# A change to a kernel

A Trainium2 kernel in raw Bass. Each change is traced through the code before it is run; then its result is given, and at the end why.

## The inputs

From the reference program:

~~~python
kernel_name = 'mk_conv_seq_d2_conv_nhwc384_r4_8acd6d'
~~~

The reference program's inputs, by name, type and shape:

~~~text
x: float32 [16, 16, 16, 96]
L0_conv_n1_g: float32 [96]
L0_conv_n1_b: float32 [96]
L0_conv_w_in: float32 [96, 192]
L0_conv_b_in: float32 [192]
L0_conv_k_conv: float32 [3, 3, 1, 192]
L0_conv_on_g: float32 [192]
L0_conv_on_b: float32 [192]
L0_conv_w_out: float32 [192, 96]
L0_conv_b_out: float32 [96]
L0_conv_n2_g: float32 [96]
L0_conv_n2_b: float32 [96]
L0_conv_w1: float32 [96, 384]
L0_conv_b1: float32 [384]
L0_conv_w2: float32 [384, 96]
L0_conv_b2: float32 [96]
L1_conv_norm1_scale: float32 [96]
L1_conv_norm1_bias: float32 [96]
L1_conv_Wu: float32 [96, 96]
L1_conv_bu: float32 [96]
L1_conv_Wg: float32 [96, 96]
L1_conv_bg: float32 [96]
L1_conv_A: float32 [96, 96]
L1_conv_norm2_scale: float32 [96]
L1_conv_norm2_bias: float32 [96]
L1_conv_mlp_w1: float32 [96, 384]
L1_conv_mlp_b1: float32 [384]
L1_conv_mlp_w2: float32 [384, 96]
L1_conv_mlp_b2: float32 [96]
~~~

## The kernel

This version passes the check below. Parts that the changes do not touch are left out, as marked.

~~~python
from contextlib import ExitStack
import concourse.bass as bass
from concourse import mybir
F32 = mybir.dt.float32
F32R = mybir.dt.float32r
ALU = mybir.AluOpType
ACT = mybir.ActivationFunctionType
IMAGES, SIDE, D = 16, 16, 96
INNER, HIDDEN, STEPS = 2 * D, 4 * D, 8
DECAY, GAIN = 0.6, 0.4
P = 128
TOKENS = SIDE * SIDE
TILES = IMAGES // 2
TILE = 2 * TOKENS
CHUNKS = TILE // P
HB = INNER - P
HJ = HIDDEN // P
ROW = SIDE + 2
IMG = (SIDE + 1) * ROW
BANK = 512
AT_A = BANK - IMG
AT_B = ROW + 2
TAPS = [(dy, dx) for dy in (-1, 0, 1) for dx in (-1, 0, 1)]
# ... lines 24 to 26 left out
T_BANK = 0
V_BANK = 6
# ... lines 29 to 31 left out
WO_COPIES = 5
L1_COPIES = 8
L1_HIGH = 4
COLS = (["n1_g", "n1_b", "b_inA", "b_inB"] + [f"kA{t}" for t in range(9)] + [f"kB{t}" for t in range(9)]
        + ["on_gA", "on_gB", "on_bA", "on_bB", "n2_g", "n2_b", "b1_0", "b1_1", "b1_2",
# ... lines 37 to 43 stand in the diff
def peeled(i, k):
    return isinstance(i, int) and i == k
def is_last(t):
    return peeled(t, TILES - 1)
def wait(engine, sem, count):
    if not isinstance(count, int) or count > 0:
        engine.wait_ge(sem, count)
def build(nc, x, cols_d, rows_d, w0_d, w1_d, mix_d, ident_d, out):
    x_d = x.rearrange("(t i p) f -> t p i f", i=2, p=P)
    out_d = out.rearrange("(t i p) f -> t p i f", i=2, p=P)
    with ExitStack() as ctx:
        def sb(name, cols, dt=F32, rows=P):
            return ctx.enter_context(nc.sbuf_tensor(name, [rows, cols], dt))
# ... lines 57 to 60 left out
        bank = {b: ctx.enter_context(nc.psum_tensor(f"bank{b}", [P, 512], F32)) for b in (0, 1, 4, 5)}
        bank[2], bank[3] = pA[:, 0:BANK], pA[:, BANK:2 * BANK]
        bank[6], bank[7] = pM[:, 0:BANK], pM[:, BANK:2 * BANK]
        pB = bank[1]
        cols = sb("cols", len(COLS))
        rows = sb("rows", 3 * D)
        w0 = sb("w0", 1248)
        w1 = sb("w1", 960)
        mix = sb("mix", 2 * TOKENS)
# ... lines 70 to 75 stand in the diff
            ("wi_h", 384), ("w1_h", 384), ("m1_h", 384), ("ug_h", 2 * D)))
        wi_l, w1_l, m1_l, ug_l = (sb(n, c, F32R) for n, c in (
            ("wi_l", 384), ("w1_l", 384), ("m1_l", 384), ("ug_l", 2 * D)))
        woA_f, woB_f = sb("woA_f", D), sb("woB_f", D)
        woA, woBB = sb("woA", D), sb("woBB", 2 * D)
        woB0, woB1 = woBB[:, 0:D], woBB[:, D:2 * D]
        a_half, lhs_ug, lhs_m1 = sb("a_half", D), sb("lhs_ug", D), sb("lhs_m1", D)
        bias = sb("bias", 16)
        brow, brow_p, wo_mean = sb("brow", D), sb("brow_p", D), sb("wo_mean", D)
        B = {n: bias[:, k:k + 1] for k, n in enumerate(
            ["b1_0", "b1_1", "b1_2", "m1_0", "m1_1", "m1_2", "u", "g", "u_neg_half", "g_half"])}
        def col(name, n=P):
            k = COLS.index(name)
            return cols[0:n, k:k + 1]
        x_all = sb("x_all", TILES * CHUNKS * D)
        st1, var1, rs1 = sb("st1", 12), sb("var1", 4), sb("rs1", 4)
# ... lines 92 to 100 left out
        cA = [sb(f"cA{k}", (2 * SIDE + 1) * SIDE) for k in range(2)]
        cB = [sb(f"cB{k}", TOKENS) for k in range(2)]
        local = sb("local", 2 * 2 * INNER)
        mixed = sb("mixed", 2 * 2 * INNER)
        mcA, mcB = sb("mcA", TILE), sb("mcB", TOKENS)
        xb, x2 = sb("xb", CHUNKS * D), sb("x2", CHUNKS * D)
        hid = sb("hid", HJ * TILE)
# ... lines 108 to 110 left out
        x4, x4b, y = sb("x4", CHUNKS * D), sb("x4b", CHUNKS * D), sb("y", CHUNKS * D)
        hid1 = sb("hid1", HJ * TILE)
        s = {n: sem(n) for n in (
# ... lines 114 to 120 stand in the diff
            "bn2_step", "var2_ready", "ln2_step", "xn2_ready", "x2b_ready", "tr2_done", "x2_split", "x2_lo",
            "hid_psum", "gelu_done", "w2_done", "x3_ready",
            "bn3_step", "var3_ready", "ln3_step", "xn3_ready", "tr3_done", "x3_split", "x3_lo", "gu_psum",
# ... lines 124 to 129 left out
        def half(h):
            return slice(h * TOKENS, (h + 1) * TOKENS)
        def rec(k, h):
            return bank[REC_BANK[2 * h + k % 2]][0:D, 0:TOKENS]
        def run(engine, body0, body1, turn, head=lambda i: None):
            for i in range(-2, 3):
                body0(i)
            for i in range(3, TILES - 2):
                body0(i)
            for i in range(TILES - 2, TILES + 1):
# ... lines 140 to 144 left out
            for i in range(3, TILES - 2):
                body1(i)
            for i in range(TILES - 2, TILES + 2):
                body1(i)
        def ln2_bank(t):
            return bank[1 if t >= TILES - 2 else 0]
        def w_out_bank(t):
            return bank[1 if t >= TILES - 1 else 0]
# ... lines 153 to 159 left out
            return v[0:D, :].rearrange("c (i p a) -> c i a p", i=2, a=2)
        def scan_psum():
# ... lines 162 to 167 stand in the diff
            shifted = (p_home(c)[:, atA:atA + (2 * SIDE + 1) * ROW], pB[:, atB:atB + SIDE * ROW])
            return [(acc[c % 2][:, :].rearrange("c (r w) -> c r w", w=SIDE),
                     src.rearrange("c (r w) -> c r w", w=ROW)[:, :, 0:SIDE])
                    for acc, src in zip((cA, cB), shifted)]
        def image(p, at):
            return p[:, at:at + SIDE * ROW].rearrange("c (r w) -> c r w", w=ROW)[:, :, 0:SIDE]
        @block.sync
        def _(sp):
# ... lines 176 to 186 left out
            sp.dma_start(w1[:, :], w1_d).then_inc(s["w1_loaded"], 16)
            for t in range(3, TILES):
                load_x(t)
            for t in range(TILES):
                sp.wait_ge(s["y_ready"], t + 1)
                sp.dma_start(out_d[t], y[:, :].rearrange("p (i f) -> p i f", i=2)).then_inc(s["y_stored"], 16)
            sp.wait_ge(s["y_stored"], 16 * TILES)
        @block.gpsimd
        def _(pool):
            pool.memset(ones[:, :], 1.0).then_inc(s["ones_set"], 1)
# ... lines 197 to 202 left out
            ones_row = ones[D:D + 1, :].unsqueeze(1).broadcast_to([1, CHUNKS, P])
            for k, (row, op) in enumerate(((xh1, ALU.mult), (xl1, ALU.subtract))):
# ... lines 205 to 210 left out
            def inverse_std(rs, var, step):
                pool.tensor_tensor(rs[:, :], var[:, :], power[:, :], ALU.pow).then_inc(step, 1)
            def minus_mean(ng, st, step):
                pool.tensor_tensor(ng[:, :], st[:, 1:12:3], minus[:, :], ALU.mult).then_inc(step, 1)
            def normalize(xn, v, ng, rs, ready):
                for k in range(CHUNKS):
                    pool.tensor_scalar(xn[:, k * D:(k + 1) * D], v[:, k * D:(k + 1) * D], ng[:, k:k + 1],
                                       rs[:, k:k + 1], ALU.add, ALU.mult).then_inc(ready, 1)
            def add_row(res, v, row, ready):
# ... lines 220 to 225 stand in the diff
                for lhs, name in ((lhs_ug, "s3"), (lhs_m1, "s4")):
                    pool.tensor_scalar(lhs[0:D, :], ident[0:D, 0:D], -1.0 / D, col(name, D), ALU.add, ALU.mult)\
                        .then_inc(s["lhs1_ready"], 1)
# ... lines 229 to 232 left out
            def setup_w_out():
                pool.wait_ge(s["wo_copied"], WO_COPIES)
                pool.wait_ge(s["rows_loaded"], 16)
                pool.tensor_tensor(brow[:, :], brow_p[:, :], rows[:, 0:D], ALU.add).then_inc(s["brow_ready"], 1)
                pool.wait_ge(s["onb_ready"], 4)
                for k, (res, v, lo, hi) in enumerate(((woA, woA_f, 0, P), (woB0, woB_f, 0, HB),
                                                      (woB1, woB_f, HB, P))):
                    wait(pool, s["wo_ready"], k)
                    pool.tensor_tensor(res[lo:hi, :], v[lo:hi, :], wo_mean[lo:hi, :], ALU.add)\
                        .then_inc(s["wo_ready"], 1)
                pool.wait_ge(s["wo_ready"], 3)
            def setup2():
                for count, low, v, high in ((3, ug_l, ug_f, ug_h), (4, m1_l, m1_f, m1_h)):
                    pool.wait_ge(s["prep_high"], count)
                    pool.tensor_tensor(low[0:D, :], v[0:D, :], high[0:D, :].bitcast(F32), ALU.subtract)\
# ... lines 248 to 253 stand in the diff
                    split_low(xl1, xc1, xh1).then_inc(s["x1_lo"], 1)
                if tile_known(g):
                    pool.wait_ge(s["x2_split"], 2 * g + 2)
                    wait(pool, s["hid_psum"], 3 * g)
# ... lines 258 to 267 stand in the diff
                    pool.wait_ge(s["varm_ready"], m + 1)
# ... lines 269 to 275 stand in the diff
                    inverse_std(rs2, var2, s["ln2_step"])
                    wait(pool, s["tr2_done"], m)
# ... lines 278 to 280 left out
                if tile_known(c):
                    pool.wait_ge(s["x_loaded"], 16 * c + 16)
                    if peeled(i, 0):
                        setup_w_out()
# ... lines 285 to 287 left out
            def ln3_std(n):
                if tile_known(n):
                    pool.wait_ge(s["var3_ready"], n + 1)
                    wait(pool, s["xn3_ready"], 4 * n)
                    inverse_std(rs3, var3, s["ln3_step"])
# ... lines 293 to 298 left out
            def head(i):
                if i == TILES - 2:
                    ln3_std(0)
                if i == TILES - 1:
                    ln3_std(1)
            def turn():
                body0(TILES + 1)
# ... lines 306 to 308 left out
            def body1(i):
                n, c, m = i + 2, i, i - 1
                if tile_known(m):
                    pool.wait_ge(s["var4_ready"], m + 1)
                    wait(pool, s["xn4_ready"], 4 * m)
                    inverse_std(rs4, var4, s["ln4_step"])
# ... lines 315 to 322 left out
        def _(act):
            act.dma_start(cols[:, :], cols_d).then_inc(s["cols_loaded"], 16)
            act.dma_start(ident[:, :], ident_d).then_inc(s["ident_loaded"], 16)
            act.dma_start(rows[:, :], rows_d.broadcast_to([P, 3 * D])).then_inc(s["rows_loaded"], 16)
            def split_high(xc, xh, src, done):
                act.activation(xc, src, ACT.Copy).then_inc(done, 1)
                act.activation(xh, src, ACT.Copy).then_inc(done, 1)
            def w0s(name, n=P):
                return w0[0:n, W0[name][0]:W0[name][1]]
            def setup_on():
                act.wait_ge(s["cols_loaded"], 16)
                act.wait_ge(s["ones_set"], 1)
                for res, name in ((onbA, "on_bA"), (onbB, "on_bB")):
                    act.activation(res[:, :], ones[:, :], ACT.Copy, scale=col(name)).then_inc(s["onb_ready"], 1)
                act.wait_ge(s["w0_loaded"], 16)
                for res, w, name in ((woA_f, "w_outA", "on_gA"), (woB_f, "w_outB", "on_gB")):
                    act.activation(res[:, :], w0s(w), ACT.Copy, scale=col(name)).then_inc(s["onb_ready"], 1)
            def setup_w1():
                act.wait_ge(s["w0_rest_loaded"], 16)
                act.activation(w1_f[0:D, :], w0s("w1", D), ACT.Copy, scale=col("n2_g", D)).then_inc(s["w1_high"], 1)
                act.wait_ge(s["w1_high"], 1)
# ... lines 344 to 354 stand in the diff
                act.activation(a_half[0:D, :], w1[0:D, W1["A"][0]:W1["A"][1]], ACT.Copy, scale=0.5)\
# ... lines 356 to 370 stand in the diff
                    act.activation(B[name][0:D], B[source][0:D], ACT.Copy, scale=scale)\
                       .then_inc(s["prep_high"], 1)
                act.activation(ug_h[0:D, :], ug_f[0:D, :], ACT.Copy).then_inc(s["prep_high"], 1)
                act.activation(m1_h[0:D, :], m1_f[0:D, :], ACT.Copy).then_inc(s["prep_high"], 1)
            def gelu0(g, banks, parts=range(HJ)):
                if 0 in parts:
                    wait(act, s["w2_done"], g)
                for j in parts:
                    act.wait_ge(s["hid_psum"], 3 * g + j + 1)
                    act.activation(hid[:, j * TILE:(j + 1) * TILE], bank[banks[j]][:, :], ACT.Gelu,
                                   bias=B[f"b1_{j}"]).then_inc(s["gelu_done"], 1)
            def split3(f):
                if tile_known(f):
# ... lines 384 to 386 left out
                    act.activation(xh3[0:D, :], bank[T_BANK][0:D, :], ACT.Copy).then_inc(s["x3_split"], 1)
            def normalize1(n):
                if not tile_known(n):
                    return
                act.wait_ge(s["ln1_step"], n + 1)
                act.wait_ge(s["x_loaded"], 16 * n + 16)
                wait(act, s["trx_done"], n)
                xt = x_tile(n)
                for k in range(CHUNKS):
                    act.activation(xn1[:, k * D:(k + 1) * D], xt[:, k * D:(k + 1) * D], ACT.Copy,
                                   scale=rs1[:, k:k + 1]).then_inc(s["xn1_ready"], 1)
            def first_taps(f, groups=(0, 1)):
                if not tile_known(f):
                    return
# ... lines 401 to 406 stand in the diff
            def body0(i):
                n, f, m, g = i + 2, i + 1, i - 1, i - 2
                if tile_known(m):
                    for k in range(2):
                        if k == 0:
                            act.wait_ge(s["cT_done"], 2 * m + 2)
                            wait(act, s["mix_done"], 2 * m)
                        act.activation(local[:, k * 384:(k + 1) * 384], bank[4 + k][:, 0:384],
# ... lines 415 to 421 stand in the diff
                    if peeled(f, 0):
# ... lines 423 to 428 stand in the diff
                    wait(act, s["hid_psum"], 3 * g)
                    split_high(xc2[0:D, :], xh2[0:D, :], ln2_bank(g)[0:D, :], s["x2_split"])
                if tile_known(m):
                    wait(act, s["mtr_done"], m)
                    wait(act, s["varm_ready"], m)
                    for a in range(2):
# ... lines 435 to 440 stand in the diff
                    act.activation(mcA[:, :], bank[4][:, :], ACT.Copy).then_inc(s["mc_ready"], 1)
                    act.activation(mcB[:, :], bank[5][:, 0:TOKENS], ACT.Copy).then_inc(s["mc_ready"], 1)
# ... lines 443 to 470 stand in the diff
            def evac_gu(c):
                if tile_known(c):
# ... lines 473 to 475 left out
                    act.activation(th[c % 2][0:D, :], bank[g_bank][0:D, :], ACT.Tanh, bias=B["g_half"][0:D],
                                   scale=0.5).then_inc(s["gu_ready"], 1)
                    act.wait_ge(s["gu_psum"], 2 * c + 2)
                    act.activation(nu[c % 2][0:D, :], bank[u_bank][0:D, :], ACT.Identity,
                                   bias=B["u_neg_half"][0:D], scale=-0.5).then_inc(s["gu_ready"], 1)
            def scale_rows(xn, v, rs, ready):
                for k in range(CHUNKS):
                    act.activation(xn[:, k * D:(k + 1) * D], v[:, k * D:(k + 1) * D], ACT.Copy,
                                   scale=rs[:, k:k + 1]).then_inc(ready, 1)
# ... lines 485 to 496 left out
            def turn():
                body0(TILES + 1)
                split3(1)
                gelu0(TILES - 1, M1_BANK)
                act.preload_act_table(ACT.Gelu_apprx_tanh)
            def body1(i):
                f, c, m, g = i + 1, i, i - 1, i - 2
                def gelu(j):
                    if tile_known(g):
# ... lines 506 to 508 left out
                        act.activation(hid1[:, j * TILE:(j + 1) * TILE], bank[M1_BANK[j]][:, :],
                                       ACT.Gelu_apprx_tanh, bias=B[f"m1_{j}"]).then_inc(s["gelu1_done"], 1)
# ... lines 511 to 517 left out
                if tile_known(m):
# ... lines 519 to 521 left out
                    act.activation(xh4[0:D, :], bank[T_BANK][0:D, :], ACT.Copy).then_inc(s["x4_split"], 1)
# ... lines 523 to 525 left out
        def _(dve):
            def pairs(v):
                return [v[:, 2 * a * D:2 * (a + 1) * D].rearrange("p (j c) -> p c j", j=2) for a in range(2)]
            def stats(st, var, sources, width, eps, step, ready, t, between=lambda a: None):
# ... lines 530 to 534 left out
                dve.tensor_scalar(var[:, :], st[:, 2:12:3], 1.0 / width, eps, ALU.mult, ALU.add).then_inc(ready, 1)
            def setup_p():
                for p in (bank[2], bank[3], pB, bank[6], bank[7]):
                    dve.memset(p[:, :], 0.0).then_inc(s["p_zero"], 1)
            def setup_lhs():
                dve.wait_ge(s["cols_loaded"], 16)
                dve.wait_ge(s["ident_loaded"], 16)
                dve.tensor_scalar(lhs_w[0:D, 0:D], ident[0:D, 0:D], -1.0 / D, col("n1_g", D),
                                  ALU.add, ALU.mult).then_inc(s["lhs_ready"], 1)
                dve.tensor_copy(lhs_w[0:D, D:D + 1], col("n1_b", D)).then_inc(s["lhs_ready"], 1)
                dve.wait_ge(s["pads_zero"], 2)
                dve.tensor_copy(lhs_bA[:, D:D + 1], col("b_inA")).then_inc(s["lhs_ready"], 1)
                dve.tensor_copy(lhs_bB[:, D:D + 1], col("b_inB")).then_inc(s["lhs_ready"], 1)
            def setup_w_in():
                dve.wait_ge(s["lhs_psum"], 1)
                dve.tensor_copy(wi_h[0:D + 1, :], bank[5][0:D + 1, 0:384]).then_inc(s["wi_ready"], 1)
                dve.wait_ge(s["wi_ready"], 1)
                dve.tensor_tensor(wi_l[0:D + 1, :], bank[5][0:D + 1, 0:384],
                                  wi_h[0:D + 1, :].bitcast(F32), ALU.subtract).then_inc(s["wi_ready"], 1)
                dve.wait_ge(s["x1_split"], 2)
# ... lines 555 to 576 left out
            def head(i):
                if i == TILES - 2:
                    ln3_stats(0)
                if i == TILES - 1:
                    ln3_stats(1)
            def body0(i):
                n, c, m, e = i + 2, i, i - 1, i - 3
                def tap(k, groups=(0, 1)):
# ... lines 585 to 595 stand in the diff
                    setup_p()
                if peeled(i, -1):
                    setup_lhs()
                    setup_w_in()
                def ln1_stats(between=lambda grp: None):
                    dve.wait_ge(s["x_loaded"], 16 * n + 16)
                    wait(dve, s["ln1_step"], n)
                    stats(st1, var1, pairs(x_tile(n)), D, EPS0, s["bn1_step"], s["var1_ready"], n, between)
                if tile_known(n) and not peeled(i, 0):
                    ln1_stats(lambda grp: tap(1, [grp]))
# ... lines 606 to 611 left out
                if peeled(i, TILES):
# ... lines 613 to 617 left out
                def mixed_stats(a):
                    if tile_known(m):
# ... lines 620 to 622 left out
                        dve.bn_stats(stm[:, 6 * a:6 * a + 6],
                                     mixed[:, a * 2 * INNER:(a + 1) * 2 * INNER].rearrange("p (j c) -> p c j", j=2))\
# ... lines 625 to 629 left out
                if tile_known(m):
                    dve.wait_ge(s["bnm_step"], 2 * m + 2)
                    dve.tensor_scalar(varm[:, :], stm[:, 2:12:3], 1.0 / INNER, EPS0, ALU.mult, ALU.add)\
# ... lines 633 to 635 left out
                if peeled(i, TILES):
                    first_h(0)
                if tile_known(m):
# ... lines 639 to 643 left out
                    for k in range(CHUNKS):
                        at = 2 * (k % 2) + k // 2
                        dve.scalar_tensor_tensor(out=x2[:, k * D:(k + 1) * D], in0=w_out_bank(m)[:, k * D:(k + 1) * D],
                                                 scalar=rsm[:, at:at + 1], in1=xb[:, k * D:(k + 1) * D],
                                                 op0=ALU.mult, op1=ALU.add).then_inc(s["x2_ready"], 1)
# ... lines 649 to 651 left out
            def step(c, k, halves=(0, 1)):
                if tile_known(c):
                    if k in (0, 2) and 0 in halves:
                        wait(dve, s["hs_step"], 2 * c - 1 + k // 2)
                    for h in halves:
                        dve.wait_ge(s["step_done"], HALF_STEPS * c + 2 * k + h + 1)
                        dve.scalar_tensor_tensor(out=moved(c, k + 1)[0:D, half(h)], in0=th[c % 2][0:D, half(h)],
                                                 scalar=1.0, in1=step_bank(k, h), op0=ALU.add, op1=ALU.mult)\
                           .then_inc(s["q_ready"], 1)
            def first_h(c):
                dve.wait_ge(s["gu_ready"], 2 * c + 2)
                wait(dve, s["h8_ready"], 2 * (c - 1))
                dve.scalar_tensor_tensor(out=hs[c % 2][0:D, :], in0=th[c % 2][0:D, :], scalar=-1.0,
                                         in1=nu[c % 2][0:D, :], op0=ALU.add, op1=ALU.mult).then_inc(s["q_ready"], 1)
# ... lines 666 to 672 left out
            def turn():
# ... lines 674 to 682 left out
                residual3(TILES - 1, bank[T_BANK])
# ... lines 684 to 719 left out
        def _(pe):
            def wc0(name, lo=0, hi=None, n=P):
                a, b = W0[name]
                return w0[0:n, a + lo:b if hi is None else a + hi]
            def wc1(name, lo=0, hi=None, n=P):
                a, b = W1[name]
                return w1[0:n, a + lo:b if hi is None else a + hi]
            def setup_w_in():
                pe.wait_ge(s["w_in_loaded"], 16)
                pe.wait_ge(s["lhs_ready"], 4)
                pe.matmul(bank[5][0:D + 1, 0:384], lhs_w[0:D, :], wc0("w_in", n=D), start=True, stop=True)
                pe.matmul(bank[5][0:D + 1, 0:P], lhs_bA[:, :], ident[:, :], start=False, stop=True,
                          skip_group_check=True)
                pe.matmul(bank[5][0:D + 1, P:P + HB], lhs_bB[0:HB, :], ident[0:HB, 0:HB], start=False, stop=True,
                          skip_group_check=True)
                pe.matmul(bank[5][0:D + 1, 3 * P - HB:3 * P], lhs_bB[0:HB, :], ident[0:HB, 0:HB], start=False,
                          stop=True, skip_group_check=True).then_inc(s["lhs_psum"], 1)
            def keep_warm(count):
                pe.wait_ge(s["ones_set"], 1)
                moving = ones[:, :].unsqueeze(1).broadcast_to([P, 2, P])
# ... lines 740 to 771 stand in the diff
                    if by_chunk is not None:
                        pe.wait_ge(by_chunk, k + 1)
                    last = pe.transpose(dst[0:D, k * P:(k + 1) * P], src[:, k * D:(k + 1) * D], ident[:, :])
                last.then_inc(done, 1)
            def three_passes(dst, wh, wl, xh, xl, first=True, last=True):
                pe.matmul(dst, wh, xh, start=first, stop=False)
                pe.matmul(dst, wh, xl, start=False, stop=False)
                return pe.matmul(dst, wl, xh, start=False, stop=last)
# ... lines 780 to 787 left out
            def mlp2(e, j, psum):
                pe.wait_ge(s["gelu_done"], 3 * e + max(j + 1, 2))
                for k in range(CHUNKS):
                    last = pe.matmul(psum[:, k * D:(k + 1) * D],
                                     hid[:, j * TILE + k * P:j * TILE + (k + 1) * P],
                                     wc0("w2", j * D, (j + 1) * D), start=(j == 0 and k == 0),
                                     stop=(j == HJ - 1), skip_group_check=True)
                if j == HJ - 1:
                    last.then_inc(s["w2_done"], 1)
            def ln3_transposes(f):
                pe.wait_ge(s["xn3_ready"], 4 * f + 4)
                if peeled(f, 0):
                    pe.wait_ge(s["x2_ready"], 4 * (TILES - 1))
                elif peeled(f, 1):
# ... lines 802 to 805 left out
            def gu(f, k):
                if k == 0:
                    pe.wait_ge(s["x3_lo"], f + 1)
# ... lines 809 to 815 stand in the diff
            def ln2_transposes(g):
                pe.wait_ge(s["xn2_ready"], 4 * g + 4)
                pe.wait_ge(s["x2_ready"], 4 * g + 4)
# ... lines 819 to 825 stand in the diff
                    if peeled(c, 0) and k == 0:
                        pe.wait_ge(s["mc_ready"], 2 * TILES)
# ... lines 828 to 833 left out
            def w_in_wait(f, n):
                if n == 0:
                    pe.wait_ge(s["x1_split"], 2 * f + 2)
                    if f == 0:
                        pe.wait_ge(s["wi_ready"], 2)
                        pe.wait_ge(s["x_rows_set"], 2)
                        pe.wait_ge(s["p_zero"], P_BANKS)
# ... lines 841 to 850 stand in the diff
                        last = pe.matmul(image(p_home(f), AT_A + im * IMG), w[0:D + 1, 0:P],
                                         x_[0:D + 1, im * TOKENS:(im + 1) * TOKENS],
# ... lines 853 to 859 stand in the diff
                                         x_[0:D + 1, im * TOKENS:(im + 1) * TOKENS],
                                         start=im == 0 and n == 0, stop=im == 1 and n == 2)
                last.then_inc(s["p_psum"], 1)
            def body0(i):
# ... lines 864 to 879 stand in the diff
                                                    acc[:, at + k * P:at + (k + 1) * P], ident[:, :])
# ... lines 881 to 900 stand in the diff
                if peeled(i, TILES):
                    ln3_transposes(0)
                if tile_known(g):
                    ln2_transposes(g)
                if tile_known(m):
# ... lines 906 to 908 left out
                    for a in range(2):
                        for k in range(2):
                            last = pe.matmul(bank[4 + a][:, 0:384],
# ... lines 912 to 923 stand in the diff
                    for im in range(2):
                        for a in range(2):
                            src = mixed[:, a * 384 + 2 * P * im:a * 384 + 2 * P * im + P]
                            k = 2 * im + a
                            pe.transpose(bank[4][:, k * P:(k + 1) * P], src, ident[:, :])
                    for a in range(2):
                        last = pe.transpose(bank[5][:, a * P:(a + 1) * P], mixed[:, a * 384 + P:a * 384 + 2 * P],
                                            ident[:, :])
                    last.then_inc(s["mtr_done"], 1)
                if peeled(i, TILES):
                    gu(0, 0)
# ... lines 935 to 945 stand in the diff
                                  start=(k == 0), stop=False, skip_group_check=True)
                    pe.wait_ge(s["mc_ready"], 2 * m + 2)
                    for a in range(2):
                        pair = w_out_bank(m)[:, 0:384].rearrange("p (i a c) -> p a i c", i=2, a=2)[:, a]
                        last = pe.matmul(pair, mcB[:, a * P:(a + 1) * P], woBB[:, :], start=False, stop=True,
                                         skip_group_check=True)
                    last.then_inc(s["wout_done"], 1)
                if mlp1_now:
                    pe.wait_ge(s["gelu_done"], 3 * g + 1)
# ... lines 955 to 963 stand in the diff
                rec_step(0, 0)
                mlp2(last - 1, 0, bank[7])
                rec_step(0, 1)
                mlp2(last - 1, 1, bank[7])
                rec_step(0, 2)
                mlp2(last - 1, 2, bank[7])
                ln2_transposes(last)
# ... lines 971 to 973 left out
                mlp1(last, 0, bank[M1_BANK[0]])
                pe.wait_ge(s["x3_ready"], last)
                mlp1(last, 1, bank[M1_BANK[1]])
                rec_step(0, 5)
                mlp1(last, 2, bank[M1_BANK[2]])
                pe.wait_ge(s["x3_lo"], 2)
                mlp2(last, 0, bank[T_BANK])
                rec_step(0, 6)
                mlp2(last, 1, bank[T_BANK])
                mlp2(last, 2, bank[T_BANK])
# ... lines 984 to 991 left out
            def body1(i):
                f, c, m, g = i + 1, i, i - 1, i - 2
                def m1(j):
                    if tile_known(g):
# ... lines 996 to 998 left out
                        elif tile_known(c):
# ... lines 1000 to 1003 left out
                def m2(j):
                    if tile_known(g):
                        pe.wait_ge(s["gelu1_done"], 3 * g + j + 1)
                        for k in range(CHUNKS):
                            last = pe.matmul(bank[V_BANK][:, k * D:(k + 1) * D],
                                             hid1[:, j * TILE + k * P:j * TILE + (k + 1) * P],
                                             wc1("m2", j * D, (j + 1) * D), start=(j == 0 and k == 0),
                                             stop=(j == HJ - 1), skip_group_check=True)
                        if j == HJ - 1:
                            last.then_inc(s["m2_done"], 1)
                m1(0)
                if tile_known(m):
                    if peeled(m, 0):
                        pe.wait_ge(s["x3_ready"], TILES)
                    else:
                        pe.wait_ge(s["x4_lo"], m)
                    for k in range(CHUNKS):
                        if k % 2 == 0:
                            pe.wait_ge(s["h8_ready"], 2 * m + 1 + k // 2)
                        last = pe.transpose(bank[T_BANK][:, k * D:(k + 1) * D], h8[0:D, k * P:(k + 1) * P],
                                            ident[0:D, 0:D])
                    last.then_inc(s["trh_done"], 1)
                m1(1)
# ... lines 1027 to 1052 left out
def kernel(**inputs):
# ... lines 1054 to 1068 left out
    taps = a["L0_conv_k_conv"].reshape(9, INNER)
# ... lines 1070 to 1083 left out
    w1 = np.zeros((P, 960), np.float32)
# ... lines 1085 to 1102 left out
~~~

## The check

Each version is built for the chip and then run in the instruction-level simulator with its race detector on. The run must end, and the outputs must be finite and agree with the reference within bounds. A version can fail by a data race, a semaphore race, a deadlock, NaN or inf, wrong values, a read of memory that it has not written, or a refusal by the build. The simulator fills memory that was never written with NaN and refuses most reads of bytes that still belong to an earlier tile. The race detector takes semaphore waits and drains, with what follows from them, as order. Queue order serves between TensorE's matmuls and transposes, except in the row-tile case below; on another engine it does not order a compute instruction's write after an earlier compute instruction's read, whatever the distance. It also counts as data races, when nothing orders them, two engines on one PSUM bank and 32-partition quadrant, reads included; two matmuls from different row tiles of one tiling mode into one bank and quadrant; and two Pool instructions in which different Q7 cores both read or both write the same 16 partitions, the cores being counted from each operand's start partition. A wait on an engine's compute instruction covers its earlier compute instructions. Most reads of SBUF or PSUM bytes last written under another tensor's name are refused, padding included.

## Change 1, to the kernel above

~~~diff
--- before.py
+++ after.py
@@ -37,7 +37,7 @@
            "s3", "c3", "bu", "bg", "s4", "c4", "m1_0", "m1_1", "m1_2"])
 W0 = {"w_in": (0, 384), "w_outA": (384, 480), "w_outB": (480, 576), "w1": (576, 960), "w2": (960, 1248)}
 W0_EARLY = 576
-WARM_UP, WARM_BETWEEN = 5, 4
+WARM_UP, TAPS_AHEAD = 5, 3
 W1 = {"Wu": (0, 96), "Wg": (96, 192), "A": (192, 288), "m1": (288, 672), "m2": (672, 960)}
 def tile_known(t):
     return not isinstance(t, int) or 0 <= t < TILES
@@ -70,6 +70,7 @@
         ident = sb("ident", P)
         ones = sb("ones", P)
         onbA, onbB = sb("onbA", P), sb("onbB", P)
+        p_first, diag = sb("p_first", AT_B + IMG + ROW + 2), sb("diag", 9 * P)
         w1_f, m1_f, ug_f = sb("w1_f", 384), sb("m1_f", 384), sb("ug_f", 2 * D)
         lhs_w, lhs_bA, lhs_bB = sb("lhs_w", D + 1), sb("lhs_bA", D + 1), sb("lhs_bB", D + 1)
         wi_h, w1_h, m1_h, ug_h = (sb(n, c, F32R) for n, c in (
@@ -114,7 +115,7 @@
             "cols_loaded", "ident_loaded", "w_in_loaded", "rows_loaded", "w0_loaded", "w0_rest_loaded", "mix_loaded",
             "w1_loaded", "ones_set", "pads_zero", "x_rows_set", "p_zero", "lhs_ready", "lhs_psum", "wi_ready",
             "onb_ready", "wo_psum", "wo_copied", "wo_ready", "brow_ready", "w1_high", "w1_low",
-            "lhs1_ready", "l1_psum", "l1_copied", "prep_high", "prep_low",
+            "lhs1_ready", "diag_ready", "first_b_psum", "first_b_ready", "l1_psum", "l1_copied", "prep_high", "prep_low",
             "x_loaded", "bn1_step", "var1_ready", "ln1_step", "xn1_ready", "trx_done", "x1_split", "x1_lo",
             "p_psum", "tap0_done", "conv_step", "cT_done", "local_ready", "mix_done", "mixed_ready",
             "bnm_step", "varm_ready", "lnm_step", "mtr_done", "mc_ready", "wout_done", "xb_ready", "x2_ready",
@@ -162,6 +163,8 @@
             return bank[0][0:D, :].rearrange("c (i a p) -> c i a p", i=2, a=2)
         def p_home(c):
             return pM if c == 1 else pA
+        def conv_count(c, k, grp):
+            return k if c == 0 else 16 * c - 8 + 2 * k - 1 + grp
         def tap_views(c, k):
             dy, dx = TAPS[k]
             atA, atB = AT_A + dy * ROW + dx, AT_B + dy * ROW + dx
@@ -220,6 +223,12 @@
                 pool.tensor_tensor(res.rearrange("p (k c) -> p k c", c=D),
                                    v.rearrange("p (k c) -> p k c", c=D),
                                    row.unsqueeze(1).broadcast_to([P, CHUNKS, D]), ALU.add).then_inc(ready, 1)
+            def setup_diag():
+                pool.wait_ge(s["cols_loaded"], 16)
+                pool.wait_ge(s["ident_loaded"], 16)
+                for k in range(9):
+                    pool.tensor_scalar(diag[:, k * P:(k + 1) * P], ident[:, :], col(f"kB{k}"), None, ALU.mult)\
+                        .then_inc(s["diag_ready"], 1)
             def setup_lhs1():
                 pool.wait_ge(s["cols_loaded"], 16)
                 pool.wait_ge(s["ident_loaded"], 16)
@@ -248,6 +257,14 @@
                         .then_inc(s["prep_low"], 1)
             def body0(i):
                 n, f, c, m, g = i + 2, i + 1, i, i - 1, i - 2
+                def ln1_std():
+                    pool.wait_ge(s["var1_ready"], n + 1)
+                    wait(pool, s["xn1_ready"], 4 * n)
+                    inverse_std(rs1, var1, s["ln1_step"])
+                if peeled(i, -1):
+                    setup_diag()
+                if peeled(i, 1):
+                    ln1_std()
                 if tile_known(f) and not peeled(f, 0):
                     pool.wait_ge(s["x1_split"], 2 * f + 2)
                     wait(pool, s["p_psum"], 2 * f)
@@ -258,10 +275,8 @@
                     split_low(xl2, xc2, xh2).then_inc(s["x2_lo"], 1)
                 if tile_known(g):
                     add_row(x_tile(g), x2[:, :], rows[:, D:2 * D], s["x2b_ready"])
-                if tile_known(n):
-                    pool.wait_ge(s["var1_ready"], n + 1)
-                    wait(pool, s["xn1_ready"], 4 * n)
-                    inverse_std(rs1, var1, s["ln1_step"])
+                if tile_known(n) and not peeled(i, 1):
+                    ln1_std()
                 if peeled(i, -1):
                     setup_lhs1()
                 if tile_known(m):
@@ -269,7 +284,7 @@
                     inverse_std(rsm, varm, s["lnm_step"])
                     if peeled(i, 1):
                         setup_w1_low()
-                    if peeled(i, 2):
+                    if peeled(i, 3):
                         setup2()
                     pool.wait_ge(s["var2_ready"], m + 1)
                     minus_mean(ng2, st2, s["ln2_step"])
@@ -344,11 +359,11 @@
                 act.activation(w1_h[0:D, :], w1_f[0:D, :], ACT.Copy).then_inc(s["w1_high"], 1)
             def setup_w_out():
                 act.wait_ge(s["wo_psum"], 1)
-                act.activation(brow_p[:, :], bank[4][:, P:P + D], ACT.Copy).then_inc(s["wo_copied"], 1)
-                act.activation(wo_mean[:, :], bank[4][:, 2 * P:2 * P + D], ACT.Copy, scale=-1.0 / INNER)\
+                act.activation(brow_p[:, :], bank[0][:, P:P + D], ACT.Copy).then_inc(s["wo_copied"], 1)
+                act.activation(wo_mean[:, :], bank[0][:, P + D:P + 2 * D], ACT.Copy, scale=-1.0 / INNER)\
                    .then_inc(s["wo_copied"], 1)
                 for j in range(HJ):
-                    act.activation(B[f"b1_{j}"], bank[4][:, j:j + 1], ACT.Identity, bias=col(f"b1_{j}"))\
+                    act.activation(B[f"b1_{j}"], bank[0][:, j:j + 1], ACT.Identity, bias=col(f"b1_{j}"))\
                        .then_inc(s["wo_copied"], 1)
             def setup1():
                 act.wait_ge(s["w1_loaded"], 16)
@@ -356,15 +371,15 @@
                    .then_inc(s["l1_copied"], 1)
                 act.wait_ge(s["l1_psum"], 1)
                 for k, name in enumerate(("u", "g")):
-                    act.activation(B[name][0:D], bank[5][0:D, 2 * D + k:2 * D + k + 1], ACT.Identity,
+                    act.activation(B[name][0:D], bank[0][0:D, HJ + k:HJ + k + 1], ACT.Identity,
                                    bias=col(f"b{name}", D)).then_inc(s["l1_copied"], 1)
                 for j in range(HJ):
-                    act.activation(B[f"m1_{j}"], bank[5][:, 2 * D + 2 + j:2 * D + 3 + j], ACT.Identity,
+                    act.activation(B[f"m1_{j}"], bank[0][:, HJ + 2 + j:HJ + 3 + j], ACT.Identity,
                                    bias=col(f"m1_{j}")).then_inc(s["l1_copied"], 1)
-                act.activation(ug_f[0:D, :], bank[5][0:D, 0:2 * D], ACT.Copy).then_inc(s["l1_copied"], 1)
+                act.activation(ug_f[0:D, :], bank[0][0:D, P + 2 * D:P + 4 * D], ACT.Copy).then_inc(s["l1_copied"], 1)
             def setup_m1():
                 act.wait_ge(s["l1_psum"], 2)
-                act.activation(m1_f[0:D, :], bank[4][0:D, 0:384], ACT.Copy).then_inc(s["l1_copied"], 1)
+                act.activation(m1_f[0:D, :], bank[7][0:D, 0:384], ACT.Copy).then_inc(s["l1_copied"], 1)
             def setup2():
                 act.wait_ge(s["l1_copied"], L1_COPIES)
                 for name, source, scale in (("u_neg_half", "u", -0.5), ("g_half", "g", 0.5)):
@@ -401,6 +416,10 @@
                 for grp in groups:
                     acc, src = tap_views(f, 0)[grp]
                     act.wait_ge(s["p_psum"], 2 * f + 1 + grp)
+                    if peeled(f, 0) and grp == 1:
+                        act.activation(p_first[:, :], pB[:, 0:p_first.shape[1]], ACT.Copy)\
+                           .then_inc(s["tap0_done"], 1)
+                        continue
                     wait(act, s["cT_done"], 2 * (f - 2) + 1 + grp)
                     act.activation(acc, src, ACT.Copy, scale=col(("kA0", "kB0")[grp]))\
                        .then_inc(s["tap0_done"], 1)
@@ -415,7 +434,7 @@
                                        ACT.Copy).then_inc(s["local_ready"], 1)
                 if peeled(i, TILES):
                     split3(0)
-                if tile_known(f):
+                def split1():
                     act.wait_ge(s["trx_done"], f + 1)
                     wait(act, s["x1_lo"], f)
                     wait(act, s["p_psum"], 2 * f)
@@ -423,6 +442,12 @@
                         act.activation(scan_order(xh1), scan_psum(), ACT.Copy).then_inc(s["x1_split"], 2)
                     else:
                         split_high(scan_order(xc1), scan_order(xh1), scan_psum(), s["x1_split"])
+                if peeled(i, 1):
+                    setup_w_out()
+                    normalize1(2)
+                    setup1()
+                elif tile_known(f):
+                    split1()
                 if tile_known(g):
                     act.wait_ge(s["tr2_done"], g + 1)
                     wait(act, s["x2_lo"], g)
@@ -435,6 +460,8 @@
                         act.wait_ge(s["mix_done"], 2 * m + a + 1)
                         act.activation(mixed[:, a * 384:(a + 1) * 384], bank[4 + a][:, 0:384],
                                        ACT.Copy).then_inc(s["mixed_ready"], 1)
+                if peeled(i, 1):
+                    split1()
                 if tile_known(m):
                     act.wait_ge(s["mtr_done"], m + 1)
                     wait(act, s["wout_done"], m)
@@ -443,28 +470,27 @@
                 first_w_in = peeled(i, -1)
                 if first_w_in:
                     first_taps(f)
-                if peeled(i, 0):
-                    setup_w_out()
-                    first_taps(f, [0])
                 if peeled(i, 1):
                     setup_w1()
                 if peeled(i, 2):
+                    setup_m1()
+                if peeled(i, 3):
                     setup2()
                 if peeled(i, TILES):
                     evac_gu(0)
                     normalize3(1)
                 if tile_known(g) and not is_last(g):
                     gelu0(g, (6, 7, 6), (0, 1))
-                normalize1(n)
+                if not peeled(i, 0):
+                    normalize1(n)
                 if tile_known(g) and not is_last(g):
                     gelu0(g, (6, 7, 6), (2,))
                 if first_w_in:
                     setup_on()
-                if peeled(i, 0):
-                    setup1()
-                    setup_m1()
-                    first_taps(f, [1])
-                elif not first_w_in:
+                else:
+                    if peeled(i, 0):
+                        act.wait_ge(s["first_b_psum"], 1)
+                        act.activation(cB[0][:, :], bank[4][:, 0:TOKENS], ACT.Copy).then_inc(s["first_b_ready"], 1)
                     first_taps(f)
                 if peeled(i, TILES - 1):
                     normalize3(0)
@@ -585,11 +611,13 @@
                     if not tile_known(c):
                         return
                     for grp in groups:
+                        if peeled(c, 0) and grp == 1:
+                            continue
                         acc, src = tap_views(c, k)[grp]
                         if k == 1:
                             dve.wait_ge(s["tap0_done"], 2 * c + 1 + grp)
                         else:
-                            dve.wait_ge(s["conv_step"], 16 * c + 2 * k - 3 + grp)
+                            dve.wait_ge(s["conv_step"], conv_count(c, k - 1, grp))
                         dve.scalar_tensor_tensor(out=acc, in0=src, scalar=col(f"k{'AB'[grp]}{k}"), in1=acc,
                                                  op0=ALU.mult, op1=ALU.add).then_inc(s["conv_step"], 1)
                 if peeled(i, -2):
@@ -740,32 +768,43 @@
                 for _ in range(count):
                     pe.matmul(bank[4][:, 0:2 * P].rearrange("p (k c) -> p k c", c=P), ones[:, :], moving,
                               start=True, stop=True)
+            def first_conv_b(taps):
+                pe.wait_ge(s["tap0_done"], 2)
+                for k in taps:
+                    pe.wait_ge(s["diag_ready"], k + 1)
+                    dy, dx = TAPS[k]
+                    last = pe.matmul(bank[4][:, 0:TOKENS].rearrange("c (r w) -> c r w", w=SIDE),
+                                     diag[:, k * P:(k + 1) * P], image(p_first, AT_B + dy * ROW + dx),
+                                     start=k == 0, stop=k == 8)
+                    if k == 8:
+                        last.then_inc(s["first_b_psum"], 1)
             def setup_w_out():
+                pe.wait_ge(s["x1_split"], 4)
                 pe.wait_ge(s["w0_loaded"], 16)
                 pe.wait_ge(s["w0_rest_loaded"], 16)
                 pe.wait_ge(s["onb_ready"], 4)
                 for j in range(HJ):
-                    pe.matmul(bank[4][:, j:j + 1], wc0("w1", j * P, (j + 1) * P, D), col("n2_b", D),
+                    pe.matmul(bank[0][:, j:j + 1], wc0("w1", j * P, (j + 1) * P, D), col("n2_b", D),
                               start=True, stop=True)
-                pe.matmul(bank[4][:, P:P + D], onbA[:, :], wc0("w_outA"), start=True, stop=False)
-                pe.matmul(bank[4][:, P:P + D], onbB[0:HB, :], wc0("w_outB", n=HB), start=False, stop=True)
-                pe.matmul(bank[4][:, 2 * P:2 * P + D], ones[:, :], woA_f[:, :], start=True, stop=False)
-                pe.matmul(bank[4][:, 2 * P:2 * P + D], ones[0:HB, :], woB_f[0:HB, :], start=False, stop=True)\
+                pe.matmul(bank[0][:, P:P + D], onbA[:, :], wc0("w_outA"), start=True, stop=False)
+                pe.matmul(bank[0][:, P:P + D], onbB[0:HB, :], wc0("w_outB", n=HB), start=False, stop=True)
+                pe.matmul(bank[0][:, P + D:P + 2 * D], ones[:, :], woA_f[:, :], start=True, stop=False)
+                pe.matmul(bank[0][:, P + D:P + 2 * D], ones[0:HB, :], woB_f[0:HB, :], start=False, stop=True)\
                   .then_inc(s["wo_psum"], 1)
             def setup1():
                 pe.wait_ge(s["w1_loaded"], 16)
                 pe.wait_ge(s["wi_ready"], 2)
                 pe.wait_ge(s["lhs1_ready"], 2)
-                pe.matmul(bank[5][0:D, 2 * D:2 * D + 1], wc1("Wu", n=D), col("c3", D), start=True, stop=True)
-                pe.matmul(bank[5][0:D, 2 * D + 1:2 * D + 2], wc1("Wg", n=D), col("c3", D), start=True, stop=True)
+                pe.matmul(bank[0][0:D, HJ:HJ + 1], wc1("Wu", n=D), col("c3", D), start=True, stop=True)
+                pe.matmul(bank[0][0:D, HJ + 1:HJ + 2], wc1("Wg", n=D), col("c3", D), start=True, stop=True)
                 for j in range(HJ):
-                    pe.matmul(bank[5][:, 2 * D + 2 + j:2 * D + 3 + j], wc1("m1", j * P, (j + 1) * P, D),
+                    pe.matmul(bank[0][:, HJ + 2 + j:HJ + 3 + j], wc1("m1", j * P, (j + 1) * P, D),
                               col("c4", D), start=True, stop=True)
-                pe.matmul(bank[5][0:D, 0:2 * D], lhs_ug[0:D, :], w1[0:D, 0:2 * D], start=True, stop=True)\
+                pe.matmul(bank[0][0:D, P + 2 * D:P + 4 * D], lhs_ug[0:D, :], w1[0:D, 0:2 * D], start=True, stop=True)\
                   .then_inc(s["l1_psum"], 1)
             def setup2():
-                pe.wait_ge(s["wo_copied"], WO_COPIES)
-                pe.matmul(bank[4][0:D, 0:384], lhs_m1[0:D, :], wc1("m1", n=D), start=True, stop=True)\
+                pe.wait_ge(s["conv_step"], conv_count(1, 8, 0))
+                pe.matmul(bank[7][0:D, 0:384], lhs_m1[0:D, :], wc1("m1", n=D), start=True, stop=True)\
                   .then_inc(s["l1_psum"], 1)
             def transposes(dst, src, done, by_chunk=None):
                 for k in range(CHUNKS):
@@ -809,7 +848,7 @@
                     if peeled(f, 0):
                         pe.wait_ge(s["prep_high"], L1_HIGH)
                         pe.wait_ge(s["prep_low"], 2)
-                        pe.wait_ge(s["conv_step"], 16 * TILES)
+                        pe.wait_ge(s["conv_step"], conv_count(TILES - 1, 8, 1))
                 w = slice((1, 0)[k] * D, ((1, 0)[k] + 1) * D)
                 three_passes(bank[gu_bank(f)[k]][0:D, :], ug_h[0:D, w], ug_l[0:D, w],
                              xh3[0:D, :], xl3[0:D, :]).then_inc(s["gu_psum"], 1)
@@ -819,7 +858,7 @@
                 if g < TILES - 2:
                     pe.wait_ge(s["x1_split"], 2 * min(g + 3, TILES - 1) + 2)
                 elif g == TILES - 2:
-                    pe.wait_ge(s["conv_step"], 16 * TILES)
+                    pe.wait_ge(s["conv_step"], conv_count(TILES - 1, 8, 1))
                 transposes(ln2_bank(g), xn2, s["tr2_done"])
             def rec_step(c, k):
                 if tile_known(c):
@@ -841,10 +880,8 @@
                 if n == 2:
                     pe.wait_ge(s["x1_lo"], f + 1)
             def w_in_a(f):
-                if f == 2:
-                    pe.wait_ge(s["conv_step"], 15)
-                elif f > 2:
-                    pe.wait_ge(s["conv_step"], 16 * f - 1)
+                if f >= 2:
+                    pe.wait_ge(s["conv_step"], conv_count(0 if f == 2 else f - 1, 8, 0))
                 for n, (w, x_) in enumerate(passes):
                     w_in_wait(f, n)
                     for im in range(2):
@@ -853,7 +890,10 @@
                                          start=n == 0, stop=n == 2)
                 last.then_inc(s["p_psum"], 1)
             def w_in_b(f):
-                wait(pe, s["conv_step"], 16 * f)
+                if f == 1:
+                    pe.wait_ge(s["tap0_done"], 2)
+                elif f > 1:
+                    pe.wait_ge(s["conv_step"], conv_count(f - 1, 8, 1))
                 for im in range(2):
                     for n, (w, x_) in enumerate(passes):
                         last = pe.matmul(image(pB, AT_B), w[0:D + 1, P * (im + 1):P * (im + 2)],
@@ -864,16 +904,16 @@
                 f, m, g, e = i + 1, i - 1, i - 2, i - 3
                 if peeled(i, -2):
                     keep_warm(WARM_UP)
-                if peeled(i, 1):
-                    pe.wait_ge(s["wo_copied"], WO_COPIES)
-                    pe.wait_ge(s["l1_copied"], L1_COPIES)
                 if tile_known(e):
                     mlp2(e, 0, bank[7])
                 if tile_known(m):
                     wait(pe, s["mc_ready"], 2 * m)
                     for grp, parts in enumerate((((0, cA[m % 2], 0), (2, cA[m % 2], 2 * P + SIDE)),
                                                  ((1, cB[m % 2], 0),))):
-                        pe.wait_ge(s["conv_step"], 16 * m + 15 + grp)
+                        if peeled(m, 0):
+                            pe.wait_ge(s["first_b_ready"], 1)
+                        if not peeled(m, 0) or grp == 0:
+                            pe.wait_ge(s["conv_step"], conv_count(m, 8, grp))
                         for k in range(2):
                             for part, acc, at in parts:
                                 last = pe.transpose(bank[4 + k][:, part * P:(part + 1) * P],
@@ -881,20 +921,30 @@
                         last.then_inc(s["cT_done"], 1)
                 if peeled(i, -1):
                     setup_w_in()
-                if peeled(i, 0):
-                    keep_warm(WARM_BETWEEN)
-                if tile_known(f):
+                def ln1_transposes():
                     if not peeled(f, 0):
                         pe.wait_ge(s["xn1_ready"], 4 * f + 4)
                     if peeled(f, 1):
                         pe.wait_ge(s["x1_lo"], 1)
+                    if peeled(f, 2):
+                        pe.wait_ge(s["wo_copied"], WO_COPIES)
+                        pe.wait_ge(s["l1_copied"], L1_COPIES - 1)
                     wait(pe, s["x1_split"], 2 * f)
                     wait(pe, s["x2_ready"], 4 * m)
                     if peeled(i, -1):
                         pe.wait_ge(s["ident_loaded"], 16)
                     transposes(bank[0], xn1, s["trx_done"], s["xn1_ready"] if peeled(f, 0) else None)
                 if peeled(i, 0):
+                    first_conv_b(range(TAPS_AHEAD))
+                if peeled(i, 1):
                     setup_w_out()
+                    setup1()
+                elif tile_known(f):
+                    ln1_transposes()
+                if peeled(i, 0):
+                    first_conv_b(range(TAPS_AHEAD, 9))
+                if peeled(i, 2):
+                    setup2()
                 if tile_known(e):
                     mlp2(e, 1, bank[7])
                     mlp2(e, 2, bank[7])
@@ -912,12 +962,14 @@
                                              mix[:, k * TOKENS + a * P:k * TOKENS + (a + 1) * P],
                                              local[:, k * 384:(k + 1) * 384], start=(k == 0), stop=(k == 1))
                         last.then_inc(s["mix_done"], 1)
+                if peeled(i, 1):
+                    ln1_transposes()
                 mlp1_now = tile_known(g) and not is_last(g)
                 if mlp1_now:
                     if peeled(g, 0):
                         pe.wait_ge(s["w1_high"], 2)
                         pe.wait_ge(s["w1_low"], 1)
-                        pe.wait_ge(s["conv_step"], 31)
+                        pe.wait_ge(s["conv_step"], conv_count(1, 8, 0))
                     mlp1(g, 0, bank[6])
                 if tile_known(m):
                     pe.wait_ge(s["mixed_ready"], 2 * m + 2)
@@ -935,11 +987,14 @@
                     gu(0, 1)
                 if mlp1_now:
                     wait(pe, s["x3_ready"], g)
+                    if peeled(g, 0):
+                        pe.wait_ge(s["l1_copied"], L1_COPIES)
                     mlp1(g, 1, bank[7])
                 if tile_known(m):
                     pe.wait_ge(s["mc_ready"], 2 * m + 1)
                     if peeled(m, 0):
                         pe.wait_ge(s["wo_ready"], 3)
+                        pe.wait_ge(s["x1_split"], 6)
                     wait(pe, s["x2_split"], 2 * m)
                     for k in range(CHUNKS):
                         pe.matmul(w_out_bank(m)[:, k * D:(k + 1) * D], mcA[:, k * P:(k + 1) * P], woA[:, :],
@@ -955,9 +1010,6 @@
                     mlp1(g, 2, bank[6])
                 if tile_known(f):
                     w_in_a(f)
-                    if peeled(i, 0):
-                        setup1()
-                        setup2()
                     w_in_b(f)
             def turn():
                 last = TILES - 1
~~~

### Trace

1. The hunks, in order.
 - Constants: `WARM_BETWEEN` is dropped and `TAPS_AHEAD` = 3 is added.
 - SBUF: `p_first` (20+306+18+2 = 346 columns) and `diag` (1152 columns).
 - Semaphores: `diag_ready`, `first_b_psum`, `first_b_ready`.
 - `conv_count` renumbers `conv_step`.
 - Pool: `setup_diag` at i=-1; `ln1_std` moves earlier at i=1; `setup2` moves to i=3.
 - ACT: `setup_w_out` and `setup1` now read bank 0, and `setup_m1` reads bank 7. `first_taps(0)` group 1 copies pB to `p_first`. `split1`, `normalize1(2)` and the setups move to i=1, 2 and 3, and cB[0] is filled from bank 4.
 - DVE: tile 0 skips group 1.
 - PE: `first_conv_b` in bank 4; the w_out and level-1 setup matmuls go to bank 0, m1 to bank 7; waits are rewritten and `ln1_transposes` is placed later at i=1.

2. `conv_count`. Tile 0 makes 8 increments (taps 1 to 8, group 0). Tile 1 tap 1 gives 9 and 10: 16-8+2-1+grp = 9+grp. Tile 7 tap 8 group 1 gives 112-8+16-1+1 = 120 = 8+7*16. A tap k of tile 0 waits for k-1, the previous tap's count. The printed uses agree. Lines 780 to 787 and 802 to 805 are left out, so any use there cannot be checked.

3. `p_first`. The ACT copy reads pB[:, 0:346] after `p_psum` >= 2. `setup_p` zeroed all of pB, and `w_in_a` waits for `p_zero`. The matmuls read from AT_B-19 = 1 up to 39+288 = 327, inside 346. `tap0_done` reaches 2 only when the copy is done, and `first_conv_b` waits for 2. `w_in_b(1)` also waits for 2 before rewriting pB, and DVE no longer reads pB for tile 0. This closes.

4. `diag`. `pool.tensor_scalar(diag[...], ident, col(f"kB{k}"), None, ALU.mult)` works on SBUF with one pointer scalar. PE waits `diag_ready` >= k+1 per tap. A diagonal stationary operand scales each channel, so nine accumulated taps equal the old sum. The group in bank 4 starts at k=0. The transposes placed between taps 2 and 3 write bank 0, so they do not clear bank 4's bits. `keep_warm` used bank 4 earlier on the same queue. Closed.

5. cB[0]. ACT writes it after `first_b_psum`. PE at i=1 waits `first_b_ready` >= 1 before either transpose group, which also protects bank 4 from the ACT read. Tile 2's `first_taps` writes cB[0] after `cT_done` >= 2. Closed.

6. Does the new order deadlock at i=0 and i=1? Pool at i=0 issues `ln1_std` for n=2, then in `setup_w_out` waits `wo_copied` >= 5. ACT supplies that at i=1, after local copies that need `cT_done` >= 2. PE gives those after `conv_step` >= 8 and `first_b_ready`; neither needs Pool past its wait, since the tile-1 split_low comes earlier in Pool's body. ACT's `normalize1(2)` needs `ln1_step` >= 3, already issued by Pool. Pool at i=1 then runs `ln1_std` first, needing `xn1_ready` >= 12, which `normalize1(2)` gives. `ln1_transposes` for f=2 waits `l1_copied` >= 7: 1 for `a_half`, 2, 3 and 1 for `ug_f`, which is 7. ACT's `split1` for f=2 follows the mixed copies, whose `mix_done` PE issues before the transposes. The printed lines show no cycle.

7. Bank 0 at i=1, before the setups. PE `setup_w_out` waits `x1_split` >= 4, so ACT has finished reading tile 1's transposes. No x2 of tile 0 is in bank 0 yet. This entry closes.

8. Bank 0 between the two setups: does anything keep PE's `setup1` off the bank while ACT reads `setup_w_out`'s results? PE's body0(1) has:
 `setup_w_out()`
 `setup1()`
 The first ends with `.then_inc(s["wo_psum"], 1)` on its last matmul. The second begins with `pe.wait_ge(s["w1_loaded"], 16)`, `pe.wait_ge(s["wi_ready"], 2)` and `pe.wait_ge(s["lhs1_ready"], 2)`, then writes `bank[0][0:D, HJ:HJ + 1]`, `bank[0][:, HJ + 2 + j:...]` and `bank[0][0:D, P + 2 * D:P + 4 * D]`.
 On ACT, `act.wait_ge(s["wo_psum"], 1)` is followed by five reads: `bank[0][:, P:P + D]`, `bank[0][:, P + D:P + 2 * D]` and `bank[0][:, j:j + 1]` for three j.
 The columns are disjoint: 0 to 2, 128 to 223 and 224 to 319 are read; 3 to 7 and 320 to 511 are written. The bank and all four quadrants are the same.

9. Could one of PE's three waits imply the ACT reads are over? `w1_loaded` comes from an SP DMA. `wi_ready` is DVE work at i=-1, which PE already waited for in `w_in_wait(0, 0)`. `lhs1_ready` comes from Pool at i=-1, ahead of Pool's own `wo_copied` wait at i=0. None follows ACT's reads. The `wo_copied` >= 5 wait stands in `ln1_transposes` under `peeled(f, 2)`, after `setup1` and the mix matmuls. The old code had w_out in bank 4 and `setup1` in bank 5, so they shared no bank.
 In the other direction, ACT's reads wait only for `wo_psum`, raised before `setup1`'s matmuls; `l1_psum` is awaited later, in ACT's `setup1`. So the five reads and the PE writes are unordered both ways. The Trainium skill's PSUM page says two engines on one bank and quadrant at once collide even at disjoint columns, and the check counts such a pair as a race.

10. The remaining places, briefly. Bank 7 for m1: PE `setup2` waits `conv_step` >= 23, tile 1's last group-0 tap, so pM is free; `mlp1(0, 1, bank[7])` waits `l1_copied` >= 8, after ACT's `setup_m1` copy. `ln1_transposes` for f=2 enters bank 0 after both ACT setups. The first w_out into bank 0 waits `x1_split` >= 6, after `split1` for f=2. These close.

11. Weighing: the numbering, the new tap path and the liveness of the queues hold on the printed lines. One fault is found: at i=1 PE's `setup1` writes bank 0 while ACT's `setup_w_out` may read it, with no wait between them on any schedule. A detector working from semaphore order should report it. The values would likely stay right, since the columns are disjoint, so the forecast is a PSUM bank conflict between PE and ACT, reported as a data race.

Verdict before the run: it fails with a data race (chance of passing: 4 in 100).

### Result

The version failed with a data race.

~~~text
PsumBankConflict: PSUM bank conflict (core 0): Activation READ(bank0) and the earlier PE WRITE(bank0) both use PSUM bank 4, partitions 0-31, and nothing orders them: the earlier instruction is PE instruction #69 and engine Activation is only synchronized with PE instructions through #63.
Prior Instruction I-2192 :  PE Matmult out=[dt.float32@bank0_set+320:[[512, 96], [1, 192]]] in=[dt.float32@w1_set:[[960, 96], [1, 192]], dt.float32@lhs_ug_set:[[96, 96], [1, 96]]] start_tensor_calc=True stop_tensor_calc=True tile_size=(128, 128) tile_position=(0, 0)  update:S[l1_psum]++1
Current Instruction I-476 : ACT Activation wait:S[wo_psum]>=1 out=[dt.float32@brow_p_set:[[96, 128], [1, 96]]] in=[dt.float32@bank0_set+128:[[512, 128], [1, 96]], 0, 1, 0] func=ActivationFunctionType.Copy  update:S[wo_copied]++1
~~~

## Trying a fix

Steps 8 and 9 found this: PE #69 is `setup1`'s last matmul, at `bank0_set+320`; Activation, synchronized only through #63 by `wo_psum`, still reads `bank0_set+128`. PE `setup1` must wait for all `WO_COPIES` before its first write.

~~~diff
--- before.py
+++ after.py
@@ -793,4 +793,5 @@
                   .then_inc(s["wo_psum"], 1)
             def setup1():
+                pe.wait_ge(s["wo_copied"], WO_COPIES)
                 pe.wait_ge(s["w1_loaded"], 16)
                 pe.wait_ge(s["wi_ready"], 2)
~~~

All five ACT reads now finish before `setup1` writes bank 0. The new wait closes no cycle: after the local copies, whose transposes PE has already issued, ACT needs only `wo_psum`, which PE raises before waiting. The reads of `setup1` are covered by `l1_copied` in `ln1_transposes`. A later fault hidden by this one, likely in a left-out count of `conv_step`, is the remaining risk; the printed waits look sound. Chance of passing: 85 in 100.

The patched version passed the check.

The run confirms that the added `wo_copied` wait cures the collision and leaves no cycle; the patched version was not run on a chip. It gives up the overlap of `setup1`'s matmuls with ACT's five copies. "must wait" is too strong: ACT could first wait for `l1_psum` >= 1. The guess of a likely left-out `conv_step` fault was not borne out.

## Why change 1 failed

The rule that decides it is in the check and on the Trainium skill's PSUM page: two engines that use one bank and 32-partition quadrant with nothing to order them can collide, at disjoint columns too. Before the change, w_out used bank 4 and `setup1` bank 5, and the later `setup2` in bank 4 waited for `wo_copied`. A chip would be exposed to harm: the page measures `PSUM_COLLISION` and wrong reads for such overlaps.

On a chip. This kernel: not run.

The trace in hindsight. Steps 8 and 9 decided it.

For a chip, step 11 is false in "The values would likely stay right, since the columns are disjoint". The PSUM page measures the collision at disjoint columns too, and finds that colliding readers mostly get wrong data; the failing run's report shows no values.

The recounted numbers hold: 9 and 10, 120, 23, 346, 327, and `l1_copied` 7.

Step 2 left uses in omitted lines open, and the failing run's report settles neither them nor step 6's absence of a cycle. The patched version's pass supports both, with one more wait on PE, and the new conv path, which the patch leaves alone.

To carry over. When results from separate PSUM banks are packed into one, check that each later matmul into a 32-partition quadrant of the bank is ordered after the other engine's reads of earlier results there, or that those reads are ordered after it; disjoint columns do not help.
